# A change to a kernel

A Trainium2 kernel in raw Bass. Each change is traced through the code before it is run; then its result is given, and at the end why.

## The inputs

From the reference program:

~~~python
kernel_name = 'mk_prb_d1_jaxref_r4_306c30'
_drawn_inputs = setup_inputs
def setup_inputs(seed: int=0):
    np.random.seed(seed)
    _w = jnp.asarray
    def _L0_attn_setup():
        import jax, jax.numpy as jnp
        import numpy as np
        import math
        NH, NKV, D = (32, 8, 128)
        def _alibi_slopes(n):
            cp2 = 2 ** math.floor(math.log2(n))
            base = 2.0 ** (-8.0 / cp2)
            slopes = base ** np.arange(1, cp2 + 1, dtype=np.float32)
            if cp2 != n:
                extra_base = 2.0 ** (-4.0 / cp2)
                extra = extra_base ** np.arange(1, 1 + 2 * (n - cp2), 2, dtype=np.float32)
                slopes = np.concatenate([slopes, extra])
            return slopes.astype(np.float32)
        key = jax.random.key(seed)
        k1, k2, k3 = jax.random.split(key, 3)
        B, S, H = (4, 256, 1024)
        qkv_out = NH * D + 2 * NKV * D
        return {'hidden_states': jax.random.normal(k1, (B, S, H), jnp.float32) * 0.02, 'w_qkv': jax.random.normal(k2, (H, qkv_out), jnp.float32) * 0.02, 'w_o': jax.random.normal(k3, (NH * D, H), jnp.float32) * 0.02}
    _L0_attn_in = _L0_attn_setup()
    def _L0_ffn_setup():
        import jax, jax.numpy as jnp
        import numpy as np
        RANKS = (8, 16, 32, 64)
        TOPK = 1
        SCALING = 1.0 / 4
        key = jax.random.key(seed)
        ks = jax.random.split(key, 7)
        D_IN, D_OUT, MAX_R, N_RANKS = (1024, 1024, 64, len(RANKS))
        B_, S_ = (4, 512)
        return {'hidden_states': jax.random.normal(ks[0], (B_, S_, D_IN), jnp.float32), 'W': jax.random.normal(ks[1], (D_OUT, D_IN), jnp.float32) * 0.02, 'b': jax.random.normal(ks[2], (D_OUT,), jnp.float32) * 0.02, 'A': jax.random.normal(ks[3], (MAX_R, D_IN), jnp.float32) * 0.02, 'B': jnp.zeros((D_OUT, MAX_R), jnp.float32) + jax.random.normal(ks[4], (D_OUT, MAX_R), jnp.float32) * 0.02, 'gate_w': jax.random.normal(ks[5], (N_RANKS, D_IN), jnp.float32) * 0.02, 'gate_b': jax.random.normal(ks[6], (N_RANKS,), jnp.float32) * 0.02}
    _L0_ffn_in = _L0_ffn_setup()
    _d = {'L0_attn_hidden_states': _L0_attn_in['hidden_states'], 'L0_attn_w_qkv': _L0_attn_in['w_qkv'], 'L0_attn_w_o': _L0_attn_in['w_o'], 'L0_ffn_W': _L0_ffn_in['W'], 'L0_ffn_b': _L0_ffn_in['b'], 'L0_ffn_A': _L0_ffn_in['A'], 'L0_ffn_B': _L0_ffn_in['B'], 'L0_ffn_gate_w': _L0_ffn_in['gate_w'], 'L0_ffn_gate_b': _L0_ffn_in['gate_b']}
    _x0 = _d['L0_attn_hidden_states']
    _d['L0_attn_hidden_states'] = jax.random.normal(jax.random.fold_in(jax.random.key(seed), 1), (4, 512, 1024), dtype=_x0.dtype)
    del _x0
    return _d
def setup_inputs(seed=0):
    import zlib
    import numpy as np
    out = dict(_drawn_inputs(seed))
    spreads = {}
    factors = {'L0_ffn_b': 3.562, 'L0_ffn_gate_b': 25.518}
    for name, (base, spread) in spreads.items():
        noise = np.random.default_rng([zlib.crc32(name.encode()), seed]).standard_normal(out[name].shape)
        drawn = base * np.exp(spread * noise) if base else spread * noise
        out[name] = jnp.asarray(drawn.astype(out[name].dtype))
    for name, factor in factors.items():
        out[name] = (out[name] * factor).astype(out[name].dtype)
    return out
~~~

## The kernel

This version passes the check below. Parts that the changes do not touch are left out, as marked.

~~~python
from contextlib import ExitStack
import numpy as np
import concourse.bass as bass
from concourse import mybir
ALU = mybir.AluOpType
ACT = mybir.ActivationFunctionType
AX = mybir.AxisListType
F32 = mybir.dt.float32
F32R = mybir.dt.float32r
P = 128
HIDDEN = 1024
HEADS = 32
KV_HEADS = 8
G = HEADS // KV_HEADS
D = 128
BATCH = 4
SEQ = 512
TOKENS = BATCH * SEQ
SCALE = float(D) ** -0.5
EPS = 1e-5
RANKS = (8, 16, 32, 64)
R = max(RANKS)
E = len(RANKS)
MASKED = 1e36
AG = R + E
LK = R + 1
PAIRS = BATCH // 2
TT = 8
KT = 4
QT = SEQ // P
NP = QT * (QT + 1) // 2 * P
OFF = [P * (i * (i + 1) // 2) for i in range(QT)]
TOFF = {0: 0, 1: 512, 3: 896, 2: 1024}
MATRICES = 7
VALUES, KEYS, FFN, Q0, Q1, Q2, Q3 = range(MATRICES)
QUERIES = {Q0: 0, Q1: 1, Q2: 2, Q3: 3}
STEPS = 7
STARTS = (0, 1, 3)
LAST = Q3
TOTAL = PAIRS * MATRICES * STEPS
UNITS = BATCH * HEADS
SETS = UNITS // G
PARTS = 2 * STEPS
SHARES = (range(0, 4), range(4, 7), range(7, 11), range(11, 14))
OUT_SUMS = ((0, 3), (1, 3), (0, 2), (0, 6), (0, 4), (1, 2), (1, 6), (1, 4))
OUT_SPLITS = ((), (0, 1), (2, 3, 4), (5, 6))
WO_SUMS_IN = ((4,), (2,), (3, 5), ())
GROUPS = SETS // 2
def block_program(nc, x, w_all, w_o, w_ag, w_lora, gate_b, consts, out):
    with ExitStack() as ctx:
        base = 16512
        def at(name, offset, shape, dt=F32):
            return nc.alloc_sbuf_tensor_at(name, shape, dt, offset=base + offset)
        def sem(name):
            return ctx.enter_context(nc.semaphore(name))
        K = 1024
# ... lines 57 to 110 left out
        acc = at("acc", 172 * K, [P, TT, HIDDEN])
        qk_s = nc.dram_tensor("qk_s", (BATCH, HEADS + KV_HEADS, P, 2, SEQ), F32).ap()
        v_s = nc.dram_tensor("v_s", (BATCH, KV_HEADS, P, 2, QT, D), F32).ap()
        acc_s = nc.dram_tensor("acc_s", (TOKENS, HIDDEN), F32).ap()
        lora_s = nc.dram_tensor("lora_s", (2, LK, HIDDEN), F32).ap()
        banks = [ctx.enter_context(nc.psum_tensor(f"ps{i}", [P, 512], F32)) for i in range(8)]
# ... lines 117 to 149 left out
        s_store_h = sem("s_store_h")
        s_store_a = sem("s_store_a")
        s_store_b = sem("s_store_b")
# ... lines 153 to 177 left out
        s_wo_hi = sem("s_wo_hi")
        s_wo_lo = sem("s_wo_lo")
        s_bias = sem("s_bias")
# ... lines 181 to 189 left out
        s_at_raw = sem("s_at_raw")
# ... lines 191 to 194 left out
        s_acc = sem("s_acc")
        s_acc_in = [sem(f"s_acc_in{i}") for i in range(TT)]
        s_out = [sem(f"s_out{i}") for i in range(TT)]
        def number(pr, m, st):
            return (pr * MATRICES + m) * STEPS + st
        def place(n):
            return n // (MATRICES * STEPS), n // STEPS % MATRICES, n % STEPS
        def bank_of(n, s):
            return banks[4 * (n % 2) + s]
        def by_act(n):
            _, m, st = place(n)
            return m != FFN and st in (0, 2, 3)
        def drained(n, s):
            before = sum(by_act(i) == by_act(n) for i in range(n))
            return (s_drain_a if by_act(n) else s_drain_v), 4 * before + s + 1
        def split(n, half):
            return 2 * n + half + 1
        def sums(pr, m):
            return 4 * (pr * MATRICES + m)
        def plain(pr, m):
            return pr * (MATRICES - 1) + m - (m > FFN)
        def stored_h(pr, m, i):
            return 16 * (4 * plain(pr, m) + i)
        def stored(pr, m, i):
            return 16 * (2 * (pr * MATRICES + m) + i)
        def stores_h(pr, m, i):
            return stored_h(pr, m, i) + 16 * 3 * (4 * pr + (min(i, 4) if m == VALUES else 4))
        def stores_r(pr, m, i):
            return stored(pr, m, i) + 16 * 3 * (2 * pr + (min(i, 2) if m == VALUES else 2))
        WEIGHT = (0, 1, 0, 3, 2, 1, 3)
        SUM = {2: 3, 3: 1, 4: 2, 5: 4}
        def loaded(pr, m, st):
            g = pr * MATRICES + m
            return 16 * ((2 * g + 2) if st == 6 else (2 * g + 1) if WEIGHT[st] == 3 else g + 1)
        def turned(pr, t):
            return [bank_of(number(pr, VALUES, 0 if t == 0 else 1), c) for c in range(4)]
        def in_tiles(bank):
            return bank[:, :].rearrange("p (k c) -> p k c", k=KT)
        def unit(n):
            pr, rest_ = n // (2 * HEADS), n % (2 * HEADS)
            g, b, h = rest_ // (2 * G), rest_ // G % 2, rest_ % G
            return pr, g, b, h
        def fills(n):
            s, c = (n - 1) // G - 1, (n - 1) % G
            if s < 0 or s >= SETS:
                return []
            return [(s, part // STEPS, part % STEPS) for part in SHARES[c]]
        def shaped(n):
            s, c = n // G - 1, n % G
            if c == 0:
                return ([], [(s, 0)]) if 0 <= s < SETS else ([], [])
            if not 0 <= s < SETS:
                return [], []
            return {1: ([(s, 1), (s, 2), (s, 3)], [(s, 4), (s, 5), (s, 6)]),
                    2: ([], [(s, i) for i in range(7, 11)]),
                    3: ([], [(s, i) for i in range(11, 14)])}[c]
        def at_blocks(s, tile):
            one, two = at_raw[s % 2]
            first, second = slice(tile * P, (tile + 1) * P), slice((tile + 2) * P, (tile + 3) * P)
            return one[:, :, first], two[:, :, first], one[:, :, second], two[:, :, second]
        def op_source(s, part):
            tile, k = part // STEPS, part % STEPS
            b11, b21, _, b22 = at_blocks(s, tile)
            return {0: b11, 1: b21, 5: b22}.get(k, op_raw[:, part])
        def making(n):
            group, since = (n - 2) // (2 * G), (n - 2) % (2 * G)
            return (group, since) if n >= 2 and group < GROUPS and since < G else (None, None)
        def out_splits(n):
            group, since = making(n)
            return [] if group is None else [(group, i) for i in OUT_SPLITS[since]]
        def out_sums_in(n):
            group, since = making(n)
            return [] if group is None else [(group, i) for i in WO_SUMS_IN[since]]
        WO_SUMS = (4, 2, 3, 5)
        def summed(group, step):
            return len(WO_SUMS) * group + WO_SUMS.index(step) + 1
        def used(group, step):
            return PARTS * (2 * group - 1) + STEPS + step + 1
        def wo_source(step):
            return {0: wo_raw[0][:, :], 1: wo_raw[1][:, :], 6: wo_raw[3][:, :], 4: wo_raw[2][:, :],
                    5: wo_raw[1][:, :]}.get(step, wo_sum[:, step, 1])
        block = ctx.enter_context(nc.Block())
        @block.sync
        def _(sp):
            sp.dma_start(ident[:, :], consts[:, SEQ:SEQ + P]).then_inc(s_ident, 16)
            def tokens(pr, t):
                if pr:
                    sp.wait_ge(s_bank, 4 * (number(pr - 1, LAST, t + 2) + 1))
                for j in range(2):
                    sp.dma_start(rows[:, 2 * t + j, :],
                                 x[bass.ds((pr * 2 + j) * SEQ + t * P, P), :]).then_inc(s_rows[2 * t + j], 16)
            def weights(pr, m, i, st):
                if st is not None:
# ... lines 288 to 296 left out
            for pr in range(PAIRS):
                for m in range(MATRICES):
                    if m == VALUES:
                        sp.wait_ge(s_xt, 2 * TT * (pr + 1))
                        sp.dma_start(ag_raw[:, :], w_ag).then_inc(s_ag_raw, 16)
                    follow = None if pr == PAIRS - 1 and m == MATRICES - 1 else (m + 1) % MATRICES
# ... lines 303 to 322 left out
                            tokens(pr + 1, 3)
            def out_block(group, i):
                half, pair = i // 2, i % 2
                head = group % KV_HEADS * G + 2 * pair
                sp.dma_start(wo_raw[i][:, :].rearrange("p (h c) -> p h c", h=2),
                             w_o[bass.ds(head * P, 2 * P), half * 512:(half + 1) * 512].rearrange("(h p) c -> p h c", p=P)
                             ).then_inc(s_wo_raw[i], 16)
            def out_weights(n):
                if n in (1, 2):
                    sp.wait_ge(s_bank, 4 * TOTAL)
                    for i in ((0, 2), (1, 3))[n - 1]:
                        out_block(0, i)
                if n in range(3, 7):
                    sp.wait_ge(s_store_h, stores_h(2, VALUES, 0))
                    sp.wait_ge(s_store_a, stores_r(2, VALUES, 0))
                    sp.wait_ge(s_store_b, stores_r(2, VALUES, 0))
                    for tt in ((0, 2), (1, 3), (4, 6), (5, 7))[n - 3]:
                        sp.dma_start(acc[:, tt, :], acc_s[bass.ds(tt * P, P), :]).then_inc(s_acc_in[tt], 16)
                group = n // (2 * G)
                if n % (2 * G) == G + 3 and group + 1 < GROUPS:
                    sp.wait_ge(s_wo_lo, STEPS * (group + 1))
                    sp.wait_ge(s_wo_sum, len(WO_SUMS) * (group + 1))
                    for i in range(4):
                        out_block(group + 1, i)
            def store_out(pr, b, t):
                tt = b * QT + t
                sp.dma_start(out[bass.ds((pr * TT + tt) * P, P), :], acc[:, tt, :]).then_inc(s_out[tt], 16)
            def results(n):
                for b in range(2):
                    last = SETS // PAIRS - 2 + b
                    if n == G * (last + 2) + 3:
                        for t in range(QT):
                            sp.wait_ge(s_acc, PARTS * last + (STEPS if t % 2 == 0 else PARTS))
                            store_out(0, b, t)
                    if n == G * (last + 2) + 4:
                        for t in range(QT):
                            tt = b * QT + t
                            sp.wait_ge(s_out[tt], 16)
                            sp.dma_start(acc[:, tt, :], acc_s[bass.ds((TT + tt) * P, P), :]).then_inc(s_acc_in[tt], 16)
            sp.wait_ge(s_bank, 4 * (number(PAIRS - 1, LAST, 2) + 1))
            for n in range(UNITS):
                pr, g, b, h = unit(n)
                s = n // G
                if n == 0:
                    sp.wait_ge(s_store_h, stores_h(1, VALUES, 0))
                    sp.wait_ge(s_store_a, stores_r(1, VALUES, 0))
                    sp.wait_ge(s_store_b, stores_r(1, VALUES, 0))
                if n >= 2:
                    sp.wait_ge(s_scores, 3 * (n - 1))
                if h == 0:
                    sp.dma_start(k[:, s % 2].bitcast(F32), qk_s[pr * 2 + b, HEADS + g]).then_inc(s_k[s % 2], 16)
                sp.dma_start(q[:, n % 2].bitcast(F32), qk_s[pr * 2 + b, g * G + h]).then_inc(s_q[n % 2], 16)
                if h == 0:
                    if n >= 2 * G:
                        sp.wait_ge(s_o, n - G)
                    sp.dma_start(v[:, s % 2].bitcast(F32),
                                 v_s[pr * 2 + b, g].rearrange("p l t d -> p l (t d)")).then_inc(s_v[s % 2], 16)
                out_weights(n)
                results(n)
            for t in range(2 * QT):
                sp.wait_ge(s_acc, PARTS * (SETS - 2 + t // QT) + (STEPS if t % 2 == 0 else PARTS))
                store_out(PAIRS - 1, t // QT, t % QT)
            for tt in range(TT):
                sp.wait_ge(s_out[tt], 16 * PAIRS)
        @block.gpsimd
        def _(pool):
            pool.dma_start(gbias[:, :], gate_b.partition_broadcast(P)).then_inc(s_const, 16)
            pool.dma_start(slopes[:, :], consts[:, SEQ + P:SEQ + P + HEADS]).then_inc(s_const, 16)
            pool.dma_start(lora_raw[0:LK, :], w_lora).then_inc(s_lora_raw, 16)
            def differences(pr, t):
# ... lines 393 to 415 left out
            def block_of(dram, pr, i, j):
                b = pr * 2 + j
                return dram[bass.ds(b * SEQ, SEQ), i * 512:(i + 1) * 512].rearrange("(t p) c -> p t c", p=P)
# ... lines 419 to 467 left out
            def out_sum(s, tile, k):
                b11, b21, b12, b22 = at_blocks(s, tile)
                to = op_raw[:, tile * STEPS + k]
                first, second = {3: (b12, b11), 2: (b22, op_raw[:, tile * STEPS + 3]), 4: (b22, b12),
                                 6: (b21, op_raw[:, tile * STEPS + 2])}[k]
                if s:
                    pool.wait_ge(s_fill, PARTS * (s - 1) + tile * STEPS + k + 1)
                if k in (2, 6):
                    pool.wait_ge(s_op_sum, len(OUT_SUMS) * s + OUT_SUMS.index((tile, {2: 3, 6: 2}[k])) + 1)
                nc.gpsimd.tensor_tensor(to, first, second, ALU.subtract).then_inc(s_op_sum, 1)
            def out_low(s, part):
                if s:
                    pool.wait_ge(s_fill, PARTS * (s - 1) + part + 1)
                pool.wait_ge(s_op_hi, PARTS * s + part + 1)
                nc.gpsimd.tensor_tensor(op_lo[:, part], op_source(s, part), op_hi[:, part].bitcast(F32),
                                        ALU.subtract).then_inc(s_op_lo, 1)
            def wo_sums(group, step):
                a11, a12, a21, a22 = (r[:, :] for r in wo_raw)
                to, first, second, op = {4: (a21, a11, a21, ALU.subtract), 2: (wo_sum[:, 2, 1], a22, a21, ALU.subtract),
                                         5: (a12, a12, wo_sum[:, 2, 1], ALU.subtract),
                                         3: (wo_sum[:, 3, 1], wo_sum[:, 2, 1], a11, ALU.add)}[step]
                if step == 4:
                    pool.wait_ge(s_wo_raw[0], 16 * (group + 1))
                    pool.wait_ge(s_wo_raw[2], 16 * (group + 1))
                if step == 2:
                    pool.wait_ge(s_wo_raw[3], 16 * (group + 1))
                if step in (2, 3) and group:
                    pool.wait_ge(s_fill, used(group, step))
                elif step in (2, 3):
                    pool.wait_ge(s_bank, 4 * TOTAL)
                if step != 4:
                    pool.wait_ge(s_wo_sum, summed(group, 4 if step == 2 else 2))
                if step == 5:
                    pool.wait_ge(s_wo_lo, STEPS * group + 2)
                for i in range(4):
                    cut = slice(i * 256, (i + 1) * 256)
                    last = nc.gpsimd.tensor_tensor(to[:, cut], first[:, cut], second[:, cut], op)
                last.then_inc(s_wo_sum, 1)
            for n in range(UNITS + G + 1):
                at_once, later = shaped(n)
                s, c = n // G - 1, n % G
                for group, step in out_sums_in(n) if c == 0 else ():
                    wo_sums(group, step)
                if c == 0 and at_once + later:
                    pool.wait_ge(s_at_raw, G * s + 2)
                    for tile, k in OUT_SUMS[0:2]:
                        out_sum(s, tile, k)
                if at_once:
                    pool.wait_ge(s_at_raw, G * (s + 1))
                    for tile, k in OUT_SUMS[2:4]:
                        out_sum(s, tile, k)
                for part in at_once:
                    out_low(*part)
                if at_once:
                    out_sum(s, *OUT_SUMS[4])
                if c == 2 and later:
                    for tile, k in OUT_SUMS[5:8]:
                        out_sum(s, tile, k)
                for part in later:
                    out_low(*part)
                for group, step in out_sums_in(n) if c != 0 else ():
                    wo_sums(group, step)
        @block.tensor
        def _(pe):
# ... lines 532 to 549 left out
            def weights_ready(n, half):
                pe.wait_ge(s_w_lo, split(n, half))
# ... lines 552 to 557 left out
            LORA = {1: (0, first_batch), 4: (1, second_batch), 5: (0, second_batch), 6: (1, (d_hi, d_lo))}
# ... lines 559 to 675 left out
            def scores(n):
                s = n // G
                if n % G == 0:
                    pe.wait_ge(s_k[s % 2], 16 * (s // 2 + 1))
                pe.wait_ge(s_q[n % 2], 16 * (n // 2 + 1))
                for c, i in enumerate((3, 2, 0, 1)):
                    if n and i != 1:
                        pe.wait_ge(s_neg_max, QT * (n - 1) + (c + 1 if i else 4))
                    cut, keys = slice(i * P, (i + 1) * P), slice(0, (i + 1) * P)
                    last = product(score_bank[i], (q[:, n % 2, 0, cut], q[:, n % 2, 1, cut]),
                                   (k[:, s % 2, 0, keys], k[:, s % 2, 1, keys]), True, True)
                    if i != 0:
                        last.then_inc(s_scores, 1)
            def transposes(n):
                pe.wait_ge(s_probs, n + 1)
                for (to, _, _), blocks in zip(t_banks, (
                        [(0, i) for i in range(4)], [(1, 1), (1, 2), (1, 3), (3, 3)], [(2, 2), (2, 3)])):
                    if to is ps_o and n:
                        pe.wait_ge(s_at_raw, n)
                    for c, (j, i) in enumerate(blocks):
                        last = pe.transpose(to[:, c * P:(c + 1) * P],
# ... lines 697 to 709 left out
            def fill_in(s, tile, k):
                part = tile * STEPS + k
                f = PARTS * s + part
                if s % 2 == 0 and tile == 0:
                    pe.wait_ge(s_wo_lo, STEPS * (s // 2) + k + 1)
                pe.wait_ge(s_op_lo, f + 1)
                if f >= 2:
                    pe.wait_ge(s_acc, f - 1)
                for kt in range(2):
                    cols = slice(kt * 512, (kt + 1) * 512)
                    last = product(fill[f % 2][:, :], (op_hi[:, part, kt, :], op_lo[:, part, kt, :]),
                                   (wo[:, k, 0, cols], wo[:, k, 1, cols]), kt == 0 and k in STARTS, kt == 1)
                last.then_inc(s_fill, 1)
# ... lines 723 to 730 left out
            for n in (TOTAL - 2, TOTAL - 1):
                for s in range(4):
                    pe.wait_ge(*drained(n, s))
            for n in range(UNITS + G + 1):
                if 1 <= n < UNITS:
                    scores(n)
                todo = fills(n)
# ... lines 738 to 748 left out
        def _(act):
            def high(to, source, signal):
                nc.scalar.activation(to, source, ACT.Copy).then_inc(signal, 1)
# ... lines 752 to 802 left out
            def leave(n):
                pr, m, st = place(n)
                if m == FFN:
                    return
                if st in (0, 2, 3):
                    res = res_b if st == 2 else res_a
                    if st == 2:
                        act.wait_ge(s_store_b, stores_r(pr, m, 0))
                    else:
                        act.wait_ge(s_store_a, stores_r(pr, m, 0 if st == 0 else 1))
                    for s in range(4):
                        act.wait_ge(s_bank, 4 * n + s + 1)
                        high(res[:, s, :], bank_of(n, s)[:, :], s_drain_a)
                    return
                i = {1: 0, 4: 1, 5: 2, 6: 3}[st]
                if st == 6:
                    act.wait_ge(s_store_h, stores_h(pr, m, 3))
                    act.wait_ge(s_res_lo, 3 * plain(pr, m) + 3)
                    for s in range(4):
                        act.wait_ge(s_bank, 4 * n + s + 1)
                        high(res_hi[:, s, :], bank_of(n, s)[:, :], s_last_hi)
                    return
                act.wait_ge(s_store_h, stores_h(pr, m, i))
                if i:
                    act.wait_ge(s_res_lo, 3 * plain(pr, m) + i)
                if m == VALUES and st == 1 and pr == 0:
                    act.wait_ge(s_lora_s, 32)
                act.wait_ge(*drained(n, 3))
                high(res_hi[:, :, :], (res_b if st == 5 else res_a)[:, :, :], s_res_hi)
            def gate_parts(pr, m, st):
                if m == VALUES and st == 0 and pr == 0:
                    act.wait_ge(s_lora_raw, 16)
                    high(lora_hi[0:LK, :], lora_raw[0:LK, :], s_lora_hi)
                if m == VALUES and st == 3:
                    act.wait_ge(s_ag_raw, 16 * (pr + 1))
                    high(ag_hi[:, :], ag_raw[:, :], s_ag_hi)
                if m == KEYS and st == 4:
                    act.wait_ge(s_gate, pr + 1)
                    nc.scalar.activation(gate_buf[:, 1], gate_buf[:, 1], ACT.Exp).then_inc(s_gate_exp, 1)
# ... lines 842 to 847 left out
            def ahead(pr, m, st):
                if m == LAST and pr + 1 < PAIRS:
                    if st == 4:
                        deviation(pr + 1, 0)
                        normalised(pr + 1, 0)
                    if st == 5:
                        deviation(pr + 1, 1)
                        normalised(pr + 1, 1)
                    if st == 6:
                        turned_tile(pr + 1, 0)
                        deviation(pr + 1, 2)
                        normalised(pr + 1, 2)
                if m == LAST and pr + 1 == PAIRS and st == 6:
                    for c in range(QT):
                        exponential(0, c)
            def transposed(n):
                for i, (ps, to, width) in enumerate(t_banks):
                    act.wait_ge(s_pt, 3 * n + i + 1)
                    high(pt_hi[:, to:to + width], ps[:, 0:width], s_pt_hi)
            def exponential(n, c):
                i = (3, 2, 0, 1)[c]
                act.wait_ge(s_neg_max, QT * n + c + 1)
                tile = probs[:, n % 2, OFF[i]:OFF[i] + (i + 1) * P]
                nc.scalar.activation(tile, tile, ACT.Exp, bias=neg_max[:, i:i + 1], scale=-1.0,
                                     accum_out=row_sum[:, i:i + 1]).then_inc(s_exp, 1)
            def outputs(n):
                s = n // G
                act.wait_ge(s_o, n + 1)
                if s >= 2:
                    act.wait_ge(s_op_lo, PARTS * (s - 1))
                high(at_raw[s % 2][n % G // 2][:, n % 2, :], ps_o[:, :], s_at_raw)
            def normalise(n):
                act.wait_ge(s_inv, n + 1)
                for i in range(QT):
                    tile = probs[:, n % 2, OFF[i]:OFF[i] + (i + 1) * P]
                    last = nc.scalar.activation(tile, tile, ACT.Copy, scale=row_inv[:, i:i + 1])
                last.then_inc(s_probs, 1)
            def out_high(s, part):
                k = part % STEPS
                if s:
                    act.wait_ge(s_fill, PARTS * (s - 1) + part + 1)
                if k in (0, 1, 5):
                    act.wait_ge(s_at_raw, G * s + (2 if k == 0 else G))
                else:
                    act.wait_ge(s_op_sum, len(OUT_SUMS) * s + OUT_SUMS.index((part // STEPS, k)) + 1)
                high(op_hi[:, part], op_source(s, part), s_op_hi)
            def out_split(group, step):
                if group:
                    act.wait_ge(s_fill, used(group, step))
                else:
                    act.wait_ge(s_bank, 4 * TOTAL)
                if step in WO_SUMS:
                    act.wait_ge(s_wo_sum, summed(group, step))
                else:
                    i = {0: 0, 1: 1, 6: 3}[step]
                    act.wait_ge(s_wo_raw[i], 16 * (group + 1))
                high(wo[:, step, 0], wo_source(step), s_wo_hi)
# ... lines 905 to 925 left out
                        gate_parts(pr, m, st)
                        ahead(pr, m, st)
                leave(number(pr, MATRICES - 1, STEPS - 1))
            for n in range(UNITS + G + 1):
                at_once, later = shaped(n)
                if 2 <= n < UNITS + 2:
                    outputs(n - 2)
                for part in at_once:
                    out_high(*part)
                if 1 <= n < UNITS:
                    exponential(n, 0)
                if 1 <= n <= UNITS:
                    transposed(n - 1)
                if 1 <= n < UNITS:
                    for c in range(1, QT):
                        exponential(n, c)
                for part in later:
                    out_high(*part)
                if n < UNITS:
                    normalise(n)
                for part in out_splits(n):
                    out_split(*part)
        @block.vector
        def _(dve):
# ... lines 950 to 954 left out
            def low(to, source, high, signal):
                nc.vector.tensor_tensor(to, source, high.bitcast(F32), ALU.subtract).then_inc(signal, 1)
# ... lines 957 to 962 left out
            def deviation(pr, t):
# ... lines 964 to 972 left out
                two = slice(2 * t, 2 * t + 2)
                nc.vector.tensor_scalar(root[:, two], moments[:, two, 1], EPS, None, ALU.add).then_inc(s_var, 1)
            def reciprocals(pr, t):
                i = pr * QT + t
# ... lines 977 to 1030 left out
            def leave(n):
                pr, m, st = place(n)
                if m == FFN:
                    res = res_b if st in (2, 5, 6) else res_a
                    if st in (0, 3):
                        dve.wait_ge(s_before_a, 16 * (2 * pr + 1 + (st == 3)))
                    if st in (2, 6):
                        dve.wait_ge(s_before_b, 16 * (2 * pr + 1 + (st == 6)))
                    if st in (1, 4, 5):
                        dve.wait_ge(s_drain_v, drained({1: n - 1, 4: n - 1, 5: n - 3}[st], 3)[1])
                    for s in range(4):
                        add(res, n, s)
                    return
                if st in (1, 4, 5):
                    res = res_b if st == 5 else res_a
                    for s in range(4):
                        dve.wait_ge(*drained({1: n - 1, 4: n - 1, 5: n - 3}[st], s))
                        add(res, n, s)
                if st == 6:
                    dve.wait_ge(s_store_b, stores_r(pr, m, 1))
                    for s in range(4):
                        dve.wait_ge(s_last_hi, 4 * plain(pr, m) + s + 1)
                        low(res_b[:, s, :], bank_of(n, s)[:, :], res_hi[:, s, :], s_drain_v)
            def results(n):
                pr, m, st = place(n)
                if m == FFN or st not in (1, 4, 5):
                    return
                res = res_b if st == 5 else res_a
                dve.wait_ge(s_res_hi, 3 * plain(pr, m) + {1: 0, 4: 1, 5: 2}[st] + 1)
                low(res[:, :, :], res[:, :, :], res_hi[:, :, :], s_res_lo)
# ... lines 1061 to 1079 left out
            def gate_parts(pr, m, st):
                if m == VALUES and st == 0 and pr == 0:
                    dve.wait_ge(s_lora_hi, 1)
                    low(lora_lo[0:LK, :], lora_raw[0:LK, :], lora_hi[0:LK, :], s_lora_lo)
                if m == VALUES and st == 3:
                    dve.wait_ge(s_ag_hi, pr + 1)
                    low(ag_lo[:, :], ag_raw[:, :], ag_hi[:, :], s_ag_lo)
                if m == KEYS and st == 3:
                    dve.wait_ge(s_const, 32)
                    dve.wait_ge(s_ag_out, 2 * (pr + 1))
                    gate_scores()
                if m == KEYS and st == 4:
                    gate_weights(pr)
                if m == KEYS and st == 5:
                    gate_masks()
                    nc.vector.memset(u_hi[R:LK, :].bitcast(F32), 1.0)
                    nc.vector.memset(u_lo[R:LK, :].bitcast(F32), 0.0)
                if m == KEYS and st == 6:
                    nc.vector.memset(d_hi[R:LK, :].bitcast(F32), 0.0)
                    nc.vector.memset(d_lo[R:LK, :].bitcast(F32), 0.0)
            def ahead(pr, m, st):
                if m == LAST and pr + 1 < PAIRS:
                    if st == 4:
                        deviation(pr + 1, 0)
                        reciprocals(pr + 1, 0)
                    if st == 5:
                        deviation(pr + 1, 1)
                        reciprocals(pr + 1, 1)
                    if st == 6:
                        turned_tile(pr + 1, 0)
                        deviation(pr + 1, 2)
                        reciprocals(pr + 1, 2)
                if m == LAST and pr + 1 == PAIRS and st == 6:
                    dve.wait_ge(s_const, 48)
                    for h in range(G):
                        bias_of(0, h)
                    maxima(0)
# ... lines 1117 to 1134 left out
            def gate_masks():
# ... lines 1136 to 1149 left out
                nc.vector.tensor_tensor(d_mask[:, :, :], u_mask[:, 0:QT, :], u_mask[:, QT:TT, :],
                                        ALU.subtract).then_inc(s_u, 1)
            def bias_of(g, h):
                nc.vector.tensor_scalar(bias[:, h, :], dist[:, :], slopes[:, g * G + h:g * G + h + 1], None,
                                        ALU.mult).then_inc(s_bias, 1)
            def maxima(n):
                pr, g, b, h = unit(n)
                dve.wait_ge(s_bias, (pr * KV_HEADS + g) * G + h + 1)
                if n >= 2:
                    dve.wait_ge(s_pt, 3 * (n - 1))
                for c, i in enumerate((3, 2, 0, 1)):
                    if i != 1:
                        dve.wait_ge(s_scores, 3 * n + c + 1)
                    nc.vector.tensor_tensor_reduce(
                        out=probs[:, n % 2, OFF[i]:OFF[i] + (i + 1) * P], in0=score_bank[i],
                        in1=bias[:, h, SEQ - (i + 1) * P:SEQ], scale=-SCALE, scalar=3e38,
                        op0=ALU.add, op1=ALU.min, accum_out=neg_max[:, i:i + 1]).then_inc(s_neg_max, 1)
                if b == 1 and (pr, g) != (PAIRS - 1, KV_HEADS - 1):
                    dve.wait_ge(s_neg_max, QT * (n + 1))
                    bias_of((g + 1) % KV_HEADS, h)
            def inverses(n):
                dve.wait_ge(s_exp, QT * (n + 1))
                if n:
                    dve.wait_ge(s_probs, n)
                nc.vector.reciprocal(row_inv[:, :], row_sum[:, :]).then_inc(s_inv, 1)
            def transposed(n):
                for i, (ps, to, width) in enumerate(t_banks):
                    dve.wait_ge(s_pt_hi, 3 * n + i + 1)
                    low(pt_lo[:, to:to + width], ps[:, 0:width], pt_hi[:, to:to + width], s_pt_lo)
            def add_fill(s, tile, k):
                pr, _, b, _ = unit(s * G)
                f = PARTS * s + tile * STEPS + k
                half, second = {0: (0, 0), 1: (0, 0), 2: (0, 1), 3: (1, 1), 4: (1, 1), 5: (0, 1), 6: (1, 0)}[k]
                tt = b * QT + 2 * second + tile
                dve.wait_ge(s_acc_in[tt], 16 * (pr + 1))
                dve.wait_ge(s_fill, f + 1)
                before = f - {1: 1, 4: 1, 5: 3}.get(k, 7)
                if before >= 0:
                    dve.wait_ge(s_acc, before + 1)
                to = acc[:, tt, half * 512:(half + 1) * 512]
                nc.vector.tensor_tensor(to, fill[f % 2][:, :], to, ALU.add).then_inc(s_acc, 1)
            def out_split(group, step):
                dve.wait_ge(s_wo_hi, STEPS * group + step + 1)
                if step == 2:
                    dve.wait_ge(s_wo_sum, len(WO_SUMS) * (group + 1))
                low(wo[:, step, 1], wo_source(step), wo[:, step, 0], s_wo_lo)
            deviation(0, 0)
# ... lines 1197 to 1222 left out
                        gate_parts(pr, m, st)
                        ahead(pr, m, st)
                leave(number(pr, MATRICES - 1, STEPS - 1))
            for n in range(UNITS + G + 1):
                todo = fills(n)
                if 1 <= n < UNITS:
                    maxima(n)
                for f in todo[:1]:
                    add_fill(*f)
                if 1 <= n <= UNITS:
                    transposed(n - 1)
                if n < UNITS:
                    inverses(n)
                for f in todo[1:]:
                    add_fill(*f)
                for part in out_splits(n):
                    out_split(*part)
def constants():
    row = np.arange(P)[:, None]
    rel = row - (np.arange(SEQ)[None, :] - (SEQ - P))
    dist = np.where(rel >= 0, np.sqrt(np.maximum(rel, 0).astype(np.float32)), np.float32(MASKED))
    slopes = np.float32(2.0 ** (-8.0 / HEADS)) ** np.arange(1, HEADS + 1, dtype=np.float32)
    rows = np.broadcast_to(-slopes.astype(np.float64) / SCALE, (P, HEADS))
    return np.concatenate([dist, np.eye(P), rows], axis=1).astype(np.float32)
def blocks(matrix):
    return matrix.reshape(2, KT, P, 2, 512).transpose(3, 0, 2, 1, 4).reshape(4, P, KT * 512)
def kernel(L0_attn_hidden_states, L0_attn_w_qkv, L0_attn_w_o, L0_ffn_W, L0_ffn_b, L0_ffn_A, L0_ffn_B,
# ... lines 1250 to 1268 left out
    args = [nc.dram_tensor(n, a.shape, F32, kind="ExternalInput").ap() for n, a in arrays.items()]
    out = nc.dram_tensor("out", (TOKENS, HIDDEN), F32, kind="ExternalOutput").ap()
# ... lines 1271 to 1274 left out
~~~

## The check

Each version is built for the chip and then run in the instruction-level simulator with its race detector on. The run must end, and the outputs must be finite and agree with the reference within bounds. A version can fail by a data race, a semaphore race, a deadlock, NaN or inf, wrong values, a read of memory that it has not written, or a refusal by the build. The simulator fills memory that was never written with NaN and refuses most reads of bytes that still belong to an earlier tile.

## Change 1, to the kernel above

~~~diff
--- before.py
+++ after.py
@@ -42,10 +42,18 @@
 SETS = UNITS // G
 PARTS = 2 * STEPS
 SHARES = (range(0, 4), range(4, 7), range(7, 11), range(11, 14))
-OUT_SUMS = ((0, 3), (1, 3), (0, 2), (0, 6), (0, 4), (1, 2), (1, 6), (1, 4))
-OUT_SPLITS = ((), (0, 1), (2, 3, 4), (5, 6))
-WO_SUMS_IN = ((4,), (2,), (3, 5), ())
-GROUPS = SETS // 2
+OUT_SUMS = ((0, 3), (0, 2), (0, 6), (0, 4), (1, 3), (1, 2), (1, 6), (1, 4))
+SUM_SHARES = (range(0, 3), range(3, 4), range(4, 7), range(7, 8))
+GROUPS = KV_HEADS
+GROUP_UNITS = SETS // GROUPS * G
+WO_SUMS = (4, 2, 3, 5)
+WO_SUMS_IN = {7: (4,), 8: (2, 3), 9: (5,)}
+WO_ORDER = (0, 1, 3, 2, 4, 5, 6)
+HIGHS_FIRST = {10: (4, 5)}
+HIGHS_LAST = {8: (0, 1), 9: (3, 2), 10: (6,)}
+LOWS_EARLY = {10: (2,)}
+LOWS_MIDDLE = {9: (0, 1), 10: (4,)}
+LOWS_LAST = {9: (3,), 10: (5, 6)}
 def block_program(nc, x, w_all, w_o, w_ag, w_lora, gate_b, consts, out):
     with ExitStack() as ctx:
         base = 16512
@@ -231,23 +239,17 @@
         def in_tiles(bank):
             return bank[:, :].rearrange("p (k c) -> p k c", k=KT)
         def unit(n):
-            pr, rest_ = n // (2 * HEADS), n % (2 * HEADS)
-            g, b, h = rest_ // (2 * G), rest_ // G % 2, rest_ % G
-            return pr, g, b, h
+            return n // (2 * G) % PAIRS, n // GROUP_UNITS, n // G % 2, n % G
         def fills(n):
-            s, c = (n - 1) // G - 1, (n - 1) % G
+            s, c = (n - 2) // G - 1, (n - 2) % G
             if s < 0 or s >= SETS:
                 return []
             return [(s, part // STEPS, part % STEPS) for part in SHARES[c]]
         def shaped(n):
-            s, c = n // G - 1, n % G
-            if c == 0:
-                return ([], [(s, 0)]) if 0 <= s < SETS else ([], [])
+            s, c = (n - 1) // G - 1, (n - 1) % G
             if not 0 <= s < SETS:
-                return [], []
-            return {1: ([(s, 1), (s, 2), (s, 3)], [(s, 4), (s, 5), (s, 6)]),
-                    2: ([], [(s, i) for i in range(7, 11)]),
-                    3: ([], [(s, i) for i in range(11, 14)])}[c]
+                return s, [], []
+            return s, [OUT_SUMS[i] for i in SUM_SHARES[c]], list(SHARES[c])
         def at_blocks(s, tile):
             one, two = at_raw[s % 2]
             first, second = slice(tile * P, (tile + 1) * P), slice((tile + 2) * P, (tile + 3) * P)
@@ -256,20 +258,15 @@
             tile, k = part // STEPS, part % STEPS
             b11, b21, _, b22 = at_blocks(s, tile)
             return {0: b11, 1: b21, 5: b22}.get(k, op_raw[:, part])
-        def making(n):
-            group, since = (n - 2) // (2 * G), (n - 2) % (2 * G)
-            return (group, since) if n >= 2 and group < GROUPS and since < G else (None, None)
-        def out_splits(n):
-            group, since = making(n)
-            return [] if group is None else [(group, i) for i in OUT_SPLITS[since]]
-        def out_sums_in(n):
-            group, since = making(n)
-            return [] if group is None else [(group, i) for i in WO_SUMS_IN[since]]
-        WO_SUMS = (4, 2, 3, 5)
+        def making(n, table):
+            group, place_ = (n + G) // GROUP_UNITS, (n + G) % GROUP_UNITS
+            return [(group, i) for i in table.get(place_, ())] if group < GROUPS else []
         def summed(group, step):
             return len(WO_SUMS) * group + WO_SUMS.index(step) + 1
+        def made(group, step):
+            return STEPS * group + WO_ORDER.index(step) + 1
         def used(group, step):
-            return PARTS * (2 * group - 1) + STEPS + step + 1
+            return PARTS * (SETS // GROUPS * group - 1) + STEPS + step + 1
         def wo_source(step):
             return {0: wo_raw[0][:, :], 1: wo_raw[1][:, :], 6: wo_raw[3][:, :], 4: wo_raw[2][:, :],
                     5: wo_raw[1][:, :]}.get(step, wo_sum[:, step, 1])
@@ -323,7 +320,7 @@
                             tokens(pr + 1, 3)
             def out_block(group, i):
                 half, pair = i // 2, i % 2
-                head = group % KV_HEADS * G + 2 * pair
+                head = group * G + 2 * pair
                 sp.dma_start(wo_raw[i][:, :].rearrange("p (h c) -> p h c", h=2),
                              w_o[bass.ds(head * P, 2 * P), half * 512:(half + 1) * 512].rearrange("(h p) c -> p h c", p=P)
                              ).then_inc(s_wo_raw[i], 16)
@@ -332,33 +329,39 @@
                     sp.wait_ge(s_bank, 4 * TOTAL)
                     for i in ((0, 2), (1, 3))[n - 1]:
                         out_block(0, i)
-                if n in range(3, 7):
-                    sp.wait_ge(s_store_h, stores_h(2, VALUES, 0))
-                    sp.wait_ge(s_store_a, stores_r(2, VALUES, 0))
-                    sp.wait_ge(s_store_b, stores_r(2, VALUES, 0))
-                    for tt in ((0, 2), (1, 3), (4, 6), (5, 7))[n - 3]:
-                        sp.dma_start(acc[:, tt, :], acc_s[bass.ds(tt * P, P), :]).then_inc(s_acc_in[tt], 16)
-                group = n // (2 * G)
-                if n % (2 * G) == G + 3 and group + 1 < GROUPS:
+                group = n // GROUP_UNITS
+                if n % GROUP_UNITS == 2 * G + 2 and group + 1 < GROUPS:
                     sp.wait_ge(s_wo_lo, STEPS * (group + 1))
                     sp.wait_ge(s_wo_sum, len(WO_SUMS) * (group + 1))
                     for i in range(4):
                         out_block(group + 1, i)
-            def store_out(pr, b, t):
-                tt = b * QT + t
-                sp.dma_start(out[bass.ds((pr * TT + tt) * P, P), :], acc[:, tt, :]).then_inc(s_out[tt], 16)
-            def results(n):
-                for b in range(2):
-                    last = SETS // PAIRS - 2 + b
-                    if n == G * (last + 2) + 3:
-                        for t in range(QT):
-                            sp.wait_ge(s_acc, PARTS * last + (STEPS if t % 2 == 0 else PARTS))
-                            store_out(0, b, t)
-                    if n == G * (last + 2) + 4:
-                        for t in range(QT):
-                            tt = b * QT + t
-                            sp.wait_ge(s_out[tt], 16)
-                            sp.dma_start(acc[:, tt, :], acc_s[bass.ds((TT + tt) * P, P), :]).then_inc(s_acc_in[tt], 16)
+            def sums_home(pr, b, t):
+                return bass.ds((pr * TT + b * QT + t) * P, P)
+            def take_in(s, tile):
+                pr, _, b, _ = unit(s * G)
+                for t in (tile, tile + 2):
+                    if s >= 2:
+                        sp.wait_ge(s_out[b * QT + t], 16 * (s // 2))
+                    sp.dma_start(acc[:, b * QT + t, :], acc_s[sums_home(pr, b, t), :]).then_inc(s_acc_in[b * QT + t], 16)
+            def put_out(s, tile):
+                pr, g, b, _ = unit(s * G)
+                sp.wait_ge(s_acc, PARTS * s + STEPS * (tile + 1))
+                for t in (tile, tile + 2):
+                    to = out if g == GROUPS - 1 else acc_s
+                    sp.dma_start(to[sums_home(pr, b, t), :], acc[:, b * QT + t, :]).then_inc(s_out[b * QT + t], 16)
+            def sums_in_and_out(n):
+                if n == 3:
+                    sp.wait_ge(s_store_h, stores_h(2, VALUES, 0))
+                    sp.wait_ge(s_store_a, stores_r(2, VALUES, 0))
+                    sp.wait_ge(s_store_b, stores_r(2, VALUES, 0))
+                if n in range(3, 7):
+                    take_in((n - 3) // 2, (n - 3) % 2)
+                for s in range(SETS):
+                    since = n - G * s - 10
+                    if since in (0, 2):
+                        put_out(s, since // 2)
+                    if since in (1, 3) and s + 2 < SETS:
+                        take_in(s + 2, since // 2)
             sp.wait_ge(s_bank, 4 * (number(PAIRS - 1, LAST, 2) + 1))
             for n in range(UNITS):
                 pr, g, b, h = unit(n)
@@ -378,12 +381,11 @@
                     sp.dma_start(v[:, s % 2].bitcast(F32),
                                  v_s[pr * 2 + b, g].rearrange("p l t d -> p l (t d)")).then_inc(s_v[s % 2], 16)
                 out_weights(n)
-                results(n)
-            for t in range(2 * QT):
-                sp.wait_ge(s_acc, PARTS * (SETS - 2 + t // QT) + (STEPS if t % 2 == 0 else PARTS))
-                store_out(PAIRS - 1, t // QT, t % QT)
+                sums_in_and_out(n)
+            for n in range(UNITS, UNITS + 3 * G):
+                sums_in_and_out(n)
             for tt in range(TT):
-                sp.wait_ge(s_out[tt], 16 * PAIRS)
+                sp.wait_ge(s_out[tt], 16 * SETS // 2)
         @block.gpsimd
         def _(pool):
             pool.dma_start(gbias[:, :], gate_b.partition_broadcast(P)).then_inc(s_const, 16)
@@ -498,34 +500,20 @@
                 if step != 4:
                     pool.wait_ge(s_wo_sum, summed(group, 4 if step == 2 else 2))
                 if step == 5:
-                    pool.wait_ge(s_wo_lo, STEPS * group + 2)
+                    pool.wait_ge(s_wo_lo, made(group, 1))
                 for i in range(4):
                     cut = slice(i * 256, (i + 1) * 256)
                     last = nc.gpsimd.tensor_tensor(to[:, cut], first[:, cut], second[:, cut], op)
                 last.then_inc(s_wo_sum, 1)
-            for n in range(UNITS + G + 1):
-                at_once, later = shaped(n)
-                s, c = n // G - 1, n % G
-                for group, step in out_sums_in(n) if c == 0 else ():
-                    wo_sums(group, step)
-                if c == 0 and at_once + later:
-                    pool.wait_ge(s_at_raw, G * s + 2)
-                    for tile, k in OUT_SUMS[0:2]:
-                        out_sum(s, tile, k)
-                if at_once:
+            for n in range(UNITS + G + 2):
+                s, new_sums, new = shaped(n)
+                if new_sums:
                     pool.wait_ge(s_at_raw, G * (s + 1))
-                    for tile, k in OUT_SUMS[2:4]:
-                        out_sum(s, tile, k)
-                for part in at_once:
-                    out_low(*part)
-                if at_once:
-                    out_sum(s, *OUT_SUMS[4])
-                if c == 2 and later:
-                    for tile, k in OUT_SUMS[5:8]:
-                        out_sum(s, tile, k)
-                for part in later:
-                    out_low(*part)
-                for group, step in out_sums_in(n) if c != 0 else ():
+                for tile, k in new_sums:
+                    out_sum(s, tile, k)
+                for part in new:
+                    out_low(s, part)
+                for group, step in making(n, WO_SUMS_IN):
                     wo_sums(group, step)
         @block.tensor
         def _(pe):
@@ -710,8 +698,8 @@
             def fill_in(s, tile, k):
                 part = tile * STEPS + k
                 f = PARTS * s + part
-                if s % 2 == 0 and tile == 0:
-                    pe.wait_ge(s_wo_lo, STEPS * (s // 2) + k + 1)
+                if s % (SETS // GROUPS) == 0 and tile == 0:
+                    pe.wait_ge(s_wo_lo, made(s // (SETS // GROUPS), k))
                 pe.wait_ge(s_op_lo, f + 1)
                 if f >= 2:
                     pe.wait_ge(s_acc, f - 1)
@@ -731,7 +719,7 @@
             for n in (TOTAL - 2, TOTAL - 1):
                 for s in range(4):
                     pe.wait_ge(*drained(n, s))
-            for n in range(UNITS + G + 1):
+            for n in range(UNITS + G + 2):
                 if 1 <= n < UNITS:
                     scores(n)
                 todo = fills(n)
@@ -887,7 +875,7 @@
                 if s:
                     act.wait_ge(s_fill, PARTS * (s - 1) + part + 1)
                 if k in (0, 1, 5):
-                    act.wait_ge(s_at_raw, G * s + (2 if k == 0 else G))
+                    act.wait_ge(s_at_raw, G * (s + 1))
                 else:
                     act.wait_ge(s_op_sum, len(OUT_SUMS) * s + OUT_SUMS.index((part // STEPS, k)) + 1)
                 high(op_hi[:, part], op_source(s, part), s_op_hi)
@@ -926,12 +914,12 @@
                         gate_parts(pr, m, st)
                         ahead(pr, m, st)
                 leave(number(pr, MATRICES - 1, STEPS - 1))
-            for n in range(UNITS + G + 1):
-                at_once, later = shaped(n)
+            for n in range(UNITS + G + 2):
+                s, _, new = shaped(n)
                 if 2 <= n < UNITS + 2:
                     outputs(n - 2)
-                for part in at_once:
-                    out_high(*part)
+                for part in making(n, HIGHS_FIRST):
+                    out_split(*part)
                 if 1 <= n < UNITS:
                     exponential(n, 0)
                 if 1 <= n <= UNITS:
@@ -939,11 +927,11 @@
                 if 1 <= n < UNITS:
                     for c in range(1, QT):
                         exponential(n, c)
-                for part in later:
-                    out_high(*part)
+                for part in new:
+                    out_high(s, part)
                 if n < UNITS:
                     normalise(n)
-                for part in out_splits(n):
+                for part in making(n, HIGHS_LAST):
                     out_split(*part)
         @block.vector
         def _(dve):
@@ -1154,7 +1142,7 @@
                                         ALU.mult).then_inc(s_bias, 1)
             def maxima(n):
                 pr, g, b, h = unit(n)
-                dve.wait_ge(s_bias, (pr * KV_HEADS + g) * G + h + 1)
+                dve.wait_ge(s_bias, g * G + h + 1)
                 if n >= 2:
                     dve.wait_ge(s_pt, 3 * (n - 1))
                 for c, i in enumerate((3, 2, 0, 1)):
@@ -1164,9 +1152,9 @@
                         out=probs[:, n % 2, OFF[i]:OFF[i] + (i + 1) * P], in0=score_bank[i],
                         in1=bias[:, h, SEQ - (i + 1) * P:SEQ], scale=-SCALE, scalar=3e38,
                         op0=ALU.add, op1=ALU.min, accum_out=neg_max[:, i:i + 1]).then_inc(s_neg_max, 1)
-                if b == 1 and (pr, g) != (PAIRS - 1, KV_HEADS - 1):
+                if b == 1 and pr == PAIRS - 1 and g + 1 < GROUPS:
                     dve.wait_ge(s_neg_max, QT * (n + 1))
-                    bias_of((g + 1) % KV_HEADS, h)
+                    bias_of(g + 1, h)
             def inverses(n):
                 dve.wait_ge(s_exp, QT * (n + 1))
                 if n:
@@ -1177,11 +1165,11 @@
                     dve.wait_ge(s_pt_hi, 3 * n + i + 1)
                     low(pt_lo[:, to:to + width], ps[:, 0:width], pt_hi[:, to:to + width], s_pt_lo)
             def add_fill(s, tile, k):
-                pr, _, b, _ = unit(s * G)
+                b = s % 2
                 f = PARTS * s + tile * STEPS + k
                 half, second = {0: (0, 0), 1: (0, 0), 2: (0, 1), 3: (1, 1), 4: (1, 1), 5: (0, 1), 6: (1, 0)}[k]
                 tt = b * QT + 2 * second + tile
-                dve.wait_ge(s_acc_in[tt], 16 * (pr + 1))
+                dve.wait_ge(s_acc_in[tt], 16 * (s // 2 + 1))
                 dve.wait_ge(s_fill, f + 1)
                 before = f - {1: 1, 4: 1, 5: 3}.get(k, 7)
                 if before >= 0:
@@ -1189,7 +1177,7 @@
                 to = acc[:, tt, half * 512:(half + 1) * 512]
                 nc.vector.tensor_tensor(to, fill[f % 2][:, :], to, ALU.add).then_inc(s_acc, 1)
             def out_split(group, step):
-                dve.wait_ge(s_wo_hi, STEPS * group + step + 1)
+                dve.wait_ge(s_wo_hi, made(group, step))
                 if step == 2:
                     dve.wait_ge(s_wo_sum, len(WO_SUMS) * (group + 1))
                 low(wo[:, step, 1], wo_source(step), wo[:, step, 0], s_wo_lo)
@@ -1223,7 +1211,7 @@
                         gate_parts(pr, m, st)
                         ahead(pr, m, st)
                 leave(number(pr, MATRICES - 1, STEPS - 1))
-            for n in range(UNITS + G + 1):
+            for n in range(UNITS + G + 2):
                 todo = fills(n)
                 if 1 <= n < UNITS:
                     maxima(n)
@@ -1231,11 +1219,17 @@
                     add_fill(*f)
                 if 1 <= n <= UNITS:
                     transposed(n - 1)
+                for part in making(n, LOWS_EARLY):
+                    out_split(*part)
                 if n < UNITS:
                     inverses(n)
-                for f in todo[1:]:
+                for f in todo[1:3]:
                     add_fill(*f)
-                for part in out_splits(n):
+                for part in making(n, LOWS_MIDDLE):
+                    out_split(*part)
+                for f in todo[3:]:
+                    add_fill(*f)
+                for part in making(n, LOWS_LAST):
                     out_split(*part)
 def constants():
     row = np.arange(P)[:, None]
~~~

### Trace

1. The diff, hunk by hunk.
 - Constants: `OUT_SUMS` is reordered, `SUM_SHARES` and the highs/lows tables are added, `GROUPS` = 8, `GROUP_UNITS` = 16, and `WO_ORDER` is added.
 - `unit`, `fills`, `shaped`: the order becomes g, pr, b, h, and both pipelines move later.
 - `making`, `made`, `used`: indices for `s_wo_hi`, `s_wo_lo`, `s_fill`.
 - SP: `out_block` heads; `acc` is swapped with `acc_s` for every set through `take_in`/`put_out` (`s_out`, `s_acc_in`, `s_acc`).
 - Pool: one loop over new sums and lows; the `wo_sums` step 5 wait.
 - PE: the `s_wo_lo` wait and one more trip.
 - ACT: highs in two places and the `s_at_raw` wait.
 - DVE: bias order, `s_acc_in` count, lows in three places.

2. Does `unit` still cover everything? n=0: pr0 g0 b0. n=4: b1. n=8: pr1 b0. n=12: pr1 b1. n=16: g1 pr0. n=127: pr1 g7 b1 h3. Each (pr,g,b,h) appears once, and set s has pr=s//2%2, g=s//4, b=s%2.

3. Pair 1 is now read from `qk_s` at n=8, where it used to be n=64. SP waits for `stores_h(1, VALUES, 0)` at n=0, which covers pair 0 only. At n==3 `sums_in_and_out` waits for `stores_h(2, VALUES, 0)` and both `stores_r(2, VALUES, 0)`. stored_h(2,0,0)=16*48 and the extra term is 16*3*8, so every pair 1 store is counted. SP is in program order, so the loads at n=8 follow.

4. Shaping. `shaped(5)` gives s=0, c=0: sums (0,3),(0,2),(0,6), parts 0..3. n=6: (0,4), parts 4..6. n=7: (1,3),(1,2),(1,6), parts 7..10. n=8: (1,4), parts 11..13. Each part's sum comes no later than its part, and sum 2 follows 3, and 6 follows 2, as the `s_op_sum` index demands. All four heads are in `at_raw` when ACT has run outputs(3) at n=5, before its highs; the pool waits `G * (s + 1)`, and new_sums is never empty for a valid set.

5. Reuse of `op_raw` and `at_raw`. Sum (0,6) of set s at n=4s+5 waits for fill part 6 of set s-1, which PE issues at 4s+3. Sum (0,2) also waits for (0,3)'s count 8s+1, so the earlier sums that read `op_raw` are complete. Writing `at_raw[s%2]` for set s waits `s_op_lo` 14(s-1), meaning sets up to s-2 are all lowered, by n=4s. No cycle.

6. Ends. `fills` runs set 0 at n=6..9 and set 31 at n=130..133; `range(UNITS + G + 2)` reaches 133. The last shaping, parts 11..13 of set 31, is at n=132. Pool, PE, ACT and DVE loops all have the new bound.

7. Weights order. Highs: n=16g+4 (0,1); +5 (3,2); +6 first (4,5), last (6). Lows: +5 middle (0,1), last (3); +6 early (2), middle (4), last (5,6). Both give 0,1,3,2,4,5,6, which is `WO_ORDER`, so `made` names the right count for each step. PE waits counts 1,2,4,3,5,6,7 for k=0..6.

8. Overwriting `wo`. `used(g, step)` = 14(4g-1)+7+step+1 is the last tile 1 fill of the last set of the former group. Set 4g-1 fills parts 7..10 at n=16g+4 and 11..13 at 16g+5. Highs for 0,1 at the end of ACT 16g+4, and 4,5 at the start of 16g+6, wait only on PE trips already reachable. For pool sums 2 and 3 at 16g+4, parts 9 and 10 belong to PE trip 16g+4, whose lows came at pool trip 16g+3.

9. Raw weight sums. Pool order is 4 (16g+3), 2,3 (16g+4), 5 (16g+5), equal to `WO_SUMS`. Step 5 overwrites `wo_raw[1]`: it waits `made(group, 1)`=7g+2, the low of step 1, and that low waited for its high. Could this hang? That low is at DVE 16g+5 middle, and needs high 1 from ACT 16g+4 and PE fills 12,13 of 16g+5. Neither needs pool step 5. DVE's low 2 (16g+6) waits for all 4(g+1) sums, so steps 3 and 5 have read `wo_sum[:, 2, 1]` before that slot is overwritten.

10. Low 2 sits after DVE `transposed(n - 1)`, and fill part 2 in the same PE trip needs it. If PE issued that fill before its transposes for n-1, a cycle would exist. The PE body that places `todo` is left out. In the passing code the fourth fill needs the second add, after `transposed` and `inverses`, so that fill must follow the transposes; the third is not settled by printed lines. No fault can be claimed from it.

11. DVE at 16g+6: add part 0, transposed, low 2, inverses, adds 1,2, low 4, add 3, lows 5,6. Adds need fills 0..3, whose lows 0,1,3 came at 16g+5 and 2 just before. High 6 follows ACT normalise(n), whose `s_inv` was already given. Fills 4..6 are at 16g+7. No cycle among printed lines.

12. `wo_raw` reload at n=16g+10 waits `s_wo_lo` 7(g+1) and `s_wo_sum` 4(g+1), so all readers are done. Heads are group*4+2*pair, matching g.

13. The `acc` swap. put_out(s,0) at n=4s+10 waits `s_acc` 14s+7; tile 0 touches tt with t=0 and 2, exactly those stored. take_in(s+2,0) at 4s+11 waits `s_out` 16*((s+2)//2), the count after the store of set s. s=2 waits 16, s=31 waits 240. `s_acc_in` wait is 16*(s//2+1), one load per visit. Only one DMA per semaphore is in flight: each put_out needs adds that waited for the load, and each take_in needs the store. This heeds the Trainium skill's DMA page, where two DMAs sharing a semaphore can satisfy a wait early.

14. DRAM hazards on `acc_s`: take_in(s) reads what put_out(s-4) wrote, count s//2-1 on the same tt, covered by its wait for s//2. put_out(s) overwrites rows that take_in(s) read, complete through `s_acc_in` then `s_acc`. Same-queue order is not relied on, which the DMA page forbids.

15. SP tail: n=128..139 covers put_out(30) at 130,132, put_out(31) at 134,136 and take_in(31,1) at 129. Groups g=7, sets 28..31, go to `out`, all 16 row blocks once. Final wait 16*32//2=256 = 16 stores per tt.

16. Bias: renewed at n=16g+12..15; maxima waits g*4+h+1. The renewal waits `s_neg_max` of the current unit, so the read of that bias is finished. Total is 32 increments, last wait 7*4+4.

17. Early aliasing: the first new writes by pool (step 4 at n=3) go to loaded `wo_raw`; `wo_sums` 2,3 wait `s_bank` 4*TOTAL at n=4, before the op sums at n=5. ACT waits it at n=4, before highs at n=5. `acc` loads keep the three store waits. No operand kind is new, and no tensor is added.

18. Weighing. No printed line gives a fault. The riskiest new access is the `acc_s` round trip per set, closed by `sp.wait_ge(s_out[b * QT + t], 16 * (s // 2))`. The remaining doubt is the unseen PE position of the third fill against low 2, which would be a deadlock. A pass is the forecast.

Verdict before the run: it passes the check (chance of passing: 87 in 100).

### Result

The version passed the check. It also gave the right result on a Trainium2 chip.

## Why change 1 passed

A near version deadlocked:

~~~text
DeadlockException: Deadlock detected!
simulate(): machine quiescent with 39 timeline(s) still parked — deadlock:
  core 0 I-1490: parked on SemWait { wait: SyncWait { sync_type: semaphore, id: 172, ant_name: Some("s_wo_sum"), wait_mode: sem_ge_imm, wait_value: Some(1), wait_reg: None }, receive_overhead_ns: 35 }
  core 0 I-19821: parked on SemWait { wait: SyncWait { sync_type: semaphore, id: 172, ant_name: Some("s_wo_sum"), wait_mode: sem_ge_imm, wait_value: Some(3), wait_reg: None }, receive_overhead_ns: 8 }
[cut]
~~~

From that version to this one:

~~~diff
--- before.py
+++ after.py
@@ -48,11 +48,11 @@
 GROUP_UNITS = SETS // GROUPS * G
 WO_SUMS = (4, 2, 3, 5)
-WO_SUMS_IN = {3: (4,), 4: (2, 3), 5: (5,)}
+WO_SUMS_IN = {7: (4,), 8: (2, 3), 9: (5,)}
 WO_ORDER = (0, 1, 3, 2, 4, 5, 6)
-HIGHS_FIRST = {6: (4, 5)}
-HIGHS_LAST = {4: (0, 1), 5: (3, 2), 6: (6,)}
-LOWS_EARLY = {6: (2,)}
-LOWS_MIDDLE = {5: (0, 1), 6: (4,)}
-LOWS_LAST = {5: (3,), 6: (5, 6)}
+HIGHS_FIRST = {10: (4, 5)}
+HIGHS_LAST = {8: (0, 1), 9: (3, 2), 10: (6,)}
+LOWS_EARLY = {10: (2,)}
+LOWS_MIDDLE = {9: (0, 1), 10: (4,)}
+LOWS_LAST = {9: (3,), 10: (5, 6)}
 def block_program(nc, x, w_all, w_o, w_ag, w_lora, gate_b, consts, out):
     with ExitStack() as ctx:
~~~

The place that could most easily break is the schedule of the output-weight sums. `making` shifts the trip: `group, place_ = (n + G) // GROUP_UNITS, (n + G) % GROUP_UNITS`, with G = 4 and `GROUP_UNITS` = 16. A table key p therefore falls on n = 16g + p - 4.

The rule comes from the code: every loop starts at n = 0, so a key below 4 has no trip for group 0. `WO_SUMS_IN = {7: (4,), 8: (2, 3), 9: (5,)}` puts step 4 at n = 3, steps 2 and 3 at n = 4, and step 5 at n = 5, so the first sum exists.

The near version's `3: (4,)` puts step 4 of group 0 at n = -1. It is never issued, and `s_wo_sum` stays at 0. Pool's step 2, at n = 0, waits `summed(group, 4 if step == 2 else 2)`, which is 1. That is likely I-1490. ACT's `out_split` of step 3 waits `summed(0, 3)` = 3, likely I-19821. Pool's own waits on this semaphore ask for 1 or 2 in group 0, and the vector engine's low of step 2 asks for 4.

The other tables move by the same four, so highs, lows and sums keep their relative order.

The trace in hindsight. Steps 7 and 9 decided it. Step 9 places the sums at 16g+3, 16g+4 and 16g+5, step 7 places the highs and lows from 16g+4 on, and step 17 names "step 4 at n=3", so group 0 gets its first sum. The near version loses exactly this. The trace did not ask whether group 0 has a trip for each key, but its numbers answer that.



Step 10 rested on the left-out tensor-engine body that places `todo`. The passing version's check and its chip run both ended, so the third fill does not deadlock against the low of step 2. The passing check also found no race in the `acc_s` round trip of steps 13 and 14.

To carry over. When a schedule is driven by a table keyed on a shifted trip number, compute the trip of the smallest key for the first group and check that the loop reaches it, since later waits count that first increment.
